# A change to a kernel

A Trainium2 kernel in Tile for eight cores. Each change is traced through the code before it is run; then its result is given, and at the end why.

## The inputs

From the reference program:

~~~python
kernel_name = 'mk_adj_resnorm_d4_adj_r2_62e921'
~~~

The reference program's inputs, by name, type and shape, before any split over the cores:

~~~text
x: bfloat16 [64, 128, 128]
adj: bfloat16 [64, 128, 128]
L0_gnn_Wq: bfloat16 [128, 128]
L0_gnn_Wk: bfloat16 [128, 128]
L0_gnn_Wv: bfloat16 [128, 128]
L1_gnn_W_l: bfloat16 [128, 128]
L1_gnn_W_r: bfloat16 [128, 128]
L1_gnn_w_attn: bfloat16 [16]
L2_gnn_W1: bfloat16 [256, 128]
L2_gnn_b1: bfloat16 [128]
L2_gnn_W2: bfloat16 [128, 128]
L2_gnn_b2: bfloat16 [128]
L2_gnn_gamma: bfloat16 [128]
L2_gnn_beta: bfloat16 [128]
L3_gnn_weight: bfloat16 [128, 128]
L3_gnn_bias: bfloat16 [128]
~~~

## The kernel

This version passes the check below.

~~~python
import numpy as np
import concourse.bass as bass
from concourse import mybir
from concourse.libnrt import PhysicalAddress, get_dma_mask_from_physical, logical_to_physical_core_id
FP32 = mybir.dt.float32
BF16 = mybir.dt.bfloat16
FP16 = mybir.dt.float16
AF = mybir.ActivationFunctionType
ALU = mybir.AluOpType
AX = mybir.AxisListType
G = 8
P = 128
NCH = 10
E = NCH * P
PIECES = [(0, 512), (512, 512), (1024, 256)]
BIG = -1.0e30
EPS = 1e-5
SLOPE = 0.2
def input_shard_spec():
    ax = ("core_a", "core_b", "hbm")
    return {"x": (ax, None, None), "adj": (ax, None, None)}
def kernel(tc, ins, outs):
    nc = tc.nc
    out = outs[0]
    nc.scalar.preload_act_table_set("natural_log_exp_and_others")
    with (
        tc.sbuf_pool(name="const", bufs=1) as cp,
        tc.sbuf_pool(name="keep", bufs=1) as kp,
        tc.psum_pool(name="pzx", bufs=2) as pzx,
        tc.psum_pool(name="pzy", bufs=1) as pzy,
        tc.psum_pool(name="pss", bufs=1) as pss,
        tc.psum_pool(name="pmy", bufs=2) as pmy,
    ):
      x4 = kp.tile([P, G, P], BF16, name="x4")
      with tc.sbuf_pool(name="work", bufs=2) as wp, tc.sbuf_pool(name="big", bufs=1) as bp, tc.sbuf_pool(name="w3", bufs=3) as w3, tc.sbuf_pool(name="w4", bufs=4) as w4:
        X = kp.tile([P, G, P], BF16, name="X")
        A = kp.tile([P, G, P], BF16, name="A")
        adj = ins["adj"].rearrange("g i j -> i g j")
        xin = ins["x"].rearrange("g n h -> n g h")
        def load(name, shape, src, eng):
            t = cp.tile(shape, BF16, name=name)
            eng.dma_start(out=t[:], in_=src)
            return t
        nc.sync.dma_start(out=A[:, 0:4, :], in_=adj[:, 0:4, :])
        nc.scalar.dma_start(out=X[:, 0:4, :], in_=xin[:, 0:4, :])
        Wq = load("Wq", [P, P], ins["L0_gnn_Wq"][:, :], nc.sync)
        Wk = load("Wk", [P, P], ins["L0_gnn_Wk"][:, :], nc.scalar)
        Wv = load("Wv", [P, P], ins["L0_gnn_Wv"][:, :], nc.sync)
        nc.sync.dma_start(out=A[:, 4:8, :], in_=adj[:, 4:8, :])
        nc.scalar.dma_start(out=X[:, 4:8, :], in_=xin[:, 4:8, :])
        Wl = load("Wl", [P, P], ins["L1_gnn_W_l"][:, :], nc.sync)
        Wr = load("Wr", [P, P], ins["L1_gnn_W_r"][:, :], nc.sync)
        rows = cp.tile([1, 6, P], BF16, name="rows")
        nc.sync.dma_start(out=rows[:, 5, 0:16], in_=ins["L1_gnn_w_attn"][:].unsqueeze(0))
        W1 = load("W1", [P, 2, P], ins["L2_gnn_W1"].rearrange("(a h) k -> h a k", a=2), nc.sync)
        W2 = load("W2", [P, P], ins["L2_gnn_W2"][:, :], nc.sync)
        for k, nm in enumerate(["L2_gnn_b1", "L2_gnn_b2", "L2_gnn_gamma", "L2_gnn_beta", "L3_gnn_bias"]):
            nc.sync.dma_start(out=rows[:, k, :], in_=ins[nm][:].unsqueeze(0))
        W3 = load("W3", [P, P], ins["L3_gnn_weight"][:, :], nc.sync)
        ones = cp.tile([P, P], BF16, name="ones")
        nc.vector.memset(ones[:], 1.0)
        ident = cp.tile([P, P], BF16, name="ident")
        nc.gpsimd.affine_select(out=ident[:], in_=ones[:], pattern=[[-1, P]], compare_op=ALU.is_equal, fill=0.0, base=0, channel_multiplier=1)
        U = cp.tile([P, P], BF16, name="U")
        nc.gpsimd.affine_select(out=U[:], in_=ones[:], pattern=[[1, P]], compare_op=ALU.is_gt, fill=0.0, base=0, channel_multiplier=-1)
        iota = cp.tile([P, E + 2], FP16, name="iota")
        nc.gpsimd.iota(iota[:], pattern=[[1, E + 2]], base=0, channel_multiplier=0, allow_small_or_imprecise_dtypes=True)
        icol = cp.tile([P, 1], BF16, name="icol")
        nc.gpsimd.iota(icol[:], pattern=[[1, 1]], base=1, channel_multiplier=1, allow_small_or_imprecise_dtypes=True)
        blk = cp.tile([P, 32], BF16, name="blk")
        nc.gpsimd.affine_select(out=blk[:], in_=ones[:, 0:32], pattern=[[-16, 32]], compare_op=ALU.is_ge, fill=0.0, base=0, channel_multiplier=1)
        nc.gpsimd.affine_select(out=blk[:], in_=blk[:], pattern=[[16, 32]], compare_op=ALU.is_ge, fill=0.0, base=15, channel_multiplier=-1)
        epsc = cp.tile([P, 1], FP32, name="epsc")
        nc.vector.memset(epsc[:], EPS)
        one_c = cp.tile([P, 1], FP32, name="one_c")
        nc.vector.memset(one_c[:], 1.0)
        ones16 = cp.tile([P, 1], BF16, name="ones16")
        nc.vector.memset(ones16[:], 1.0)
        C = cp.tile([P, P], BF16, name="C")
        nc.vector.tensor_scalar(out=C[:], in0=ident[:], scalar1=-1.0 / P, scalar2=None, op0=ALU.add)
        icolp = cp.tile([P, 32], BF16, name="icolp")
        icoln = cp.tile([P, 32], BF16, name="icoln")
        def mm(o, l, r, start=True, stop=True, **kw):
            nc.tensor.matmul(o, lhsT=l, rhs=r, start=start, stop=stop, **kw)
        Mqk = cp.tile([P, P], BF16, name="Mqk")
        WvTC = cp.tile([P, P], BF16, name="WvTC")
        WlrT = cp.tile([P, 2, P], BF16, name="WlrT")
        colsf = cp.tile([P, 8], FP32, name="colsf")
        W2c = cp.tile([P, P], BF16, name="W2c")
        W3c = cp.tile([P, P], BF16, name="W3c")
        gC = cp.tile([P, P], BF16, name="gC")
        b2c = cp.tile([P, 1], FP32, name="b2c")
        bg = cp.tile([P, 2], BF16, name="bg")
        rows2 = cp.tile([2, P], BF16, name="rows2")
        biasC = cp.tile([1, P], BF16, name="biasC")
        b1row = cp.tile([1, 2, P], BF16, name="b1row")
        wblk = cp.tile([P, 32], BF16, name="wblk")
        wblk8 = cp.tile([P, 32], BF16, name="wblk8")
        Wsl = cp.tile([P, 32], BF16, name="Wsl")
        def prep0():
            wps = pzy.tile([P, 512], FP32, name="zy")
            mm(wps[:, 0:128], Wq[:], Wk[:])
            nc.scalar.copy(out=Mqk[:], in_=wps[:, 0:128])
            mm(wps[:, 128:256], Wv[:], C[:])
            nc.scalar.copy(out=WvTC[:], in_=wps[:, 128:256])
        def prep1():
            wps = pzy.tile([P, 512], FP32, name="zy")
            mm(wps[:, 0:128], Wl[:], ident[:])
            mm(wps[:, 128:256], Wr[:], ident[:])
            nc.scalar.copy(out=WlrT[:].rearrange("p a b -> p (a b)"), in_=wps[:, 0:256])
            nc.gpsimd.tensor_copy(out=icolp[:], in_=icol[:].to_broadcast([P, 32]))
            nc.gpsimd.tensor_scalar(out=icoln[:], in0=icolp[:], scalar1=-1.0, scalar2=None, op0=ALU.mult)
            wex = cp.tile([1, 8, 16], BF16, name="wex")
            nc.gpsimd.tensor_copy(out=wex[:], in_=rows[:, 5, 0:16].unsqueeze(1).to_broadcast([1, 8, 16]))
            mm(wps[:, 256:257], wex[:].rearrange("o h f -> o (h f)"), ones[0:1, 0:1])
            nc.vector.tensor_copy(out=colsf[:, 5:6], in_=wps[:, 256:257])
            nc.vector.tensor_scalar(out=wblk[:], in0=blk[:], scalar1=colsf[:, 5:6], scalar2=None, op0=ALU.mult)
            nc.vector.tensor_scalar(out=wblk8[:], in0=wblk[:], scalar1=1.0 - SLOPE, scalar2=None, op0=ALU.mult)
            mm(wps[:, 288:320], Wl[:], wblk[:])
            nc.vector.tensor_scalar(out=Wsl[:], in0=wps[:, 288:320], scalar1=SLOPE, scalar2=None, op0=ALU.mult)
        def prep2():
            for src, dst in ((W2, W2c), (W3, W3c)):
                m = cp.tile([P, 1], FP32, name="wm")
                nc.vector.tensor_reduce(out=m[:], in_=src[:], axis=AX.X, op=ALU.add)
                nc.vector.tensor_scalar(out=m[:], in0=m[:], scalar1=1.0 / P, scalar2=None, op0=ALU.mult)
                nc.vector.tensor_scalar(out=dst[:], in0=src[:], scalar1=m[:], scalar2=None, op0=ALU.subtract)
            rps = pzy.tile([P, 512], FP32, name="zy")
            for k in (1, 2, 3):
                mm(rps[:, 300 + k : 301 + k], rows[:, k, :], ones[0:1, 0:1])
            nc.vector.tensor_copy(out=colsf[:, 1:4], in_=rps[:, 301:304])
            cb = cp.tile([P, 2], BF16, name="cb")
            nc.vector.tensor_copy(out=cb[:, 0:1], in_=rps[:, 301:302])
            mm(rps[:, 308:309], rows[:, 4, :], ones[0:1, 0:1])
            nc.vector.tensor_copy(out=cb[:, 1:2], in_=rps[:, 308:309])
            nc.vector.tensor_scalar(out=gC[:], in0=C[:], scalar1=colsf[:, 2:3], scalar2=None, op0=ALU.mult)
            mm(rps[:, 310:311], C[:], cb[:, 0:1])
            nc.vector.tensor_copy(out=b2c[:], in_=rps[:, 310:311])
            nc.vector.tensor_copy(out=bg[:, 0:1], in_=colsf[:, 3:4])
            nc.vector.tensor_tensor(out=bg[:, 1:2], in0=b2c[:], in1=colsf[:, 2:3], op=ALU.mult)
            mm(rps[0:2, 0:128], bg[:], C[:])
            nc.vector.tensor_copy(out=rows2[:], in_=rps[0:2, 0:128])
            mm(rps[0:1, 128:256], cb[:, 1:2], C[:])
            nc.vector.tensor_copy(out=biasC[:], in_=rps[0:1, 128:256])
            nc.vector.memset(b1row[:], 0.0)
            nc.vector.tensor_copy(out=b1row[:, 0, :], in_=rows[:, 0, :])
        deg = cp.tile([P, G], FP32, name="deg")
        degb = cp.tile([P, G], BF16, name="degb")
        lo = cp.tile([P, G], FP32, name="lo")
        hi = cp.tile([P, G], FP32, name="hi")
        him1 = cp.tile([P, G], FP32, name="him1")
        half = cp.tile([P, G], FP32, name="half")
        nmid = cp.tile([P, G], FP32, name="nmid")
        dn = cp.tile([P, G], FP32, name="dn")
        R = kp.tile([P, G, P], FP16, name="R")
        x1 = kp.tile([P, G, P], BF16, name="x1")
        x2 = kp.tile([P, G, P], BF16, name="x2")
        x3 = kp.tile([P, G, P], BF16, name="x3")
        AnT = kp.tile([P, G, P], BF16, name="AnT")
        SI, SJ, SIT = [None] * G, [None] * G, [None] * G
        scale = float(P) ** -0.5
        def zx(shape=(P, 4, P), dt=FP32):
            return pzx.tile(list(shape), dt, name="zx")
        def zy(shape=(P, 4, P), dt=FP32):
            return pzy.tile(list(shape), dt, name="zy")
        def sct(i, n):
            return pss.tile([P, n], FP32, name=f"sc{i}")
        def sm(shape, dt=FP32):
            return pmy.tile(list(shape), dt, name="my")
        def flat(ap):
            return ap.rearrange("p a b -> p (a b)")
        def evac(eng, o, i):
            if eng == "act":
                nc.scalar.copy(out=o, in_=i)
            else:
                nc.vector.tensor_copy(out=o, in_=i)
        def rsqrt_act(t, src, n, bias):
            nc.scalar.activation(out=t, in_=src, func=AF.Ln, bias=bias, scale=1.0 / n)
            nc.scalar.activation(out=t, in_=t, func=AF.Exp, scale=-0.5)
        def ln_graph(y, dst):
            sq = wp.tile([P, P], BF16, name="sq")
            ss = w4.tile([P, 1], FP32, name="ss")
            nc.scalar.activation(out=sq[:], in_=y, func=AF.Square, accum_out=ss[:])
            rsqrt_act(ss[:], ss[:], P, epsc[:])
            nc.vector.tensor_scalar(out=dst, in0=y, scalar1=ss[:], scalar2=None, op0=ALU.mult)
        def transpose4(src, name, m):
            ps = m([P, 4, P], BF16)
            for k in range(4):
                nc.tensor.transpose(ps[:, k, :], src[:, k, :], ident[:])
            t = wp.tile([P, 4, P], BF16, name=name)
            evac("act", t[:], ps[:])
            return t
        def degrees(q):
            s = slice(4 * q, 4 * q + 4)
            nc.vector.tensor_reduce(out=deg[:, s], in_=A[:, s, :], axis=AX.X, op=ALU.add)
            nc.vector.tensor_copy(out=degb[:, s], in_=deg[:, s])
            lops = zy([P, 4])
            mm(lops[:, 0:4], U[:], degb[:, s])
            nc.vector.tensor_copy(out=lo[:, s], in_=lops[:, 0:4])
            nc.vector.tensor_tensor(out=hi[:, s], in0=lo[:, s], in1=deg[:, s], op=ALU.add)
            nc.vector.tensor_scalar(out=him1[:, s], in0=hi[:, s], scalar1=-1.0, scalar2=None, op0=ALU.add)
            if True:
                nc.vector.tensor_scalar(out=half[:, s], in0=deg[:, s], scalar1=0.5, scalar2=None, op0=ALU.mult)
                nc.vector.scalar_tensor_tensor(out=nmid[:, s], in0=lo[:, s], scalar=-1.0, in1=half[:, s], op0=ALU.mult, op1=ALU.subtract)
                nc.vector.tensor_scalar(out=nmid[:, s], in0=nmid[:, s], scalar1=0.5, scalar2=None, op0=ALU.add)
            nc.scalar.activation(out=dn[:, s], in_=deg[:, s], func=AF.Ln, bias=one_c[:], scale=1.0)
            nc.scalar.activation(out=dn[:, s], in_=dn[:, s], func=AF.Exp, scale=-0.5)
        def structure(g, z):
            t = wp.tile([P, E], FP16, name="sit_t")
            si = kp.tile([P, E], BF16, name=f"SI{g}")
            nc.scalar.activation(out=t[:], in_=iota[:, 0:E], func=AF.Abs, bias=nmid[:, g : g + 1])
            nc.vector.tensor_scalar(out=si[:], in0=t[:], scalar1=half[:, g : g + 1], scalar2=None, op0=ALU.is_lt)
            cum = wp.tile([P, P], FP16, name="cum")
            nc.vector.tensor_tensor_scan(out=cum[:], data0=A[:, g, :], data1=A[:, g, :], initial=lo[:, g : g + 1], op0=ALU.add, op1=ALU.bypass)
            nc.vector.tensor_tensor(out=R[:, g, :], in0=cum[:], in1=A[:, g, :], op=ALU.mult)
            ie = pss.tile([P, NCH], FP32, name=f"sc{g % 3}") if g < 4 else sm([P, NCH])
            for c in range(NCH):
                mm(ie[:, c : c + 1], si[:, c * P : (c + 1) * P], icol[:])
            ies = kp.tile([P, NCH], FP32, name=f"ies{g}")
            nc.scalar.copy(out=ies[:], in_=ie[:, 0:NCH])
            sit = kp.tile([P, NCH, P], BF16, name=f"SIT{g}")
            for c in range(NCH):
                nc.gpsimd.tensor_scalar(out=sit[:, c, :], in0=iota[:, 1 : P + 1], scalar1=ies[:, c : c + 1], scalar2=None, op0=ALU.is_equal)
            yield
            sj = kp.tile([P, E], BF16, name=f"SJ{g}")
            for (o, w) in PIECES:
                ps = flat(z()[:])
                mm(ps[:, 0:w], R[:, g, :], si[:, o : o + w])
                nc.vector.tensor_tensor(out=sj[:, o : o + w], in0=ps[:, 0:w], in1=iota[:, o + 1 : o + w + 1], op=ALU.is_equal)
                yield
            SI[g], SJ[g], SIT[g] = si, sj, sit
        def layer0(q, z, m):
            g0 = 4 * q
            mbias = wp.tile([P, 4, P], BF16, name="mbias")
            nc.vector.tensor_scalar(out=mbias[:], in0=A[:, g0 : g0 + 4, :], scalar1=0.0, scalar2=BIG, op0=ALU.is_equal, op1=ALU.mult)
            xT = transpose4(X[:, g0 : g0 + 4, :], "xT", m)
            yield
            tps = z()
            mm(flat(tps[:]), Mqk[:], flat(xT[:]))
            TT = wp.tile([P, 4, P], BF16, name="TT")
            evac("act", TT[:], tps[:])
            yield
            lps = z()
            for k in range(4):
                mm(lps[:, k, :], TT[:, k, :], xT[:, k, :])
            em = wp.tile([P, 4, P], FP32, name="em")
            nc.vector.scalar_tensor_tensor(out=em[:], in0=lps[:], scalar=scale, in1=mbias[:], op0=ALU.mult, op1=ALU.add)
            mx = wp.tile([P, 4], FP32, name="mx")
            nc.vector.tensor_reduce(out=mx[:], in_=em[:], axis=AX.X, op=ALU.max, negate=True)
            yield
            pe = wp.tile([P, 4, P], BF16, name="pe")
            sm = wp.tile([P, 4], FP32, name="sm")
            for k in range(4):
                nc.scalar.activation(out=pe[:, k, :], in_=em[:, k, :], func=AF.Exp, bias=mx[:, k : k + 1], accum_out=sm[:, k : k + 1])
            nc.vector.reciprocal(out=sm[:], in_=sm[:])
            yield
            pr = wp.tile([P, 4, P], BF16, name="pr")
            for k in range(4):
                nc.vector.scalar_tensor_tensor(out=pr[:, k, :], in0=pe[:, k, :], scalar=sm[:, k : k + 1], in1=A[:, g0 + k, :], op0=ALU.mult, op1=ALU.add)
            yield
            pT = transpose4(pr, "pT", m)
            yield
            px = z()
            for k in range(4):
                mm(px[:, k, :], X[:, g0 + k, :], pT[:, k, :])
            pxT = wp.tile([P, 4, P], BF16, name="pxT")
            evac("act", pxT[:], px[:])
            yield
            y = z()
            for k in range(4):
                mm(y[:, k, :], pxT[:, k, :], WvTC[:], True, False)
                mm(y[:, k, :], xT[:, k, :], C[:], False, True)
            sq = wp.tile([P, P], BF16, name="sq")
            ss = wp.tile([P, 4], FP32, name="ss0")
            for k in range(4):
                nc.scalar.activation(out=sq[:], in_=y[:, k, :], func=AF.Square, accum_out=ss[:, k : k + 1])
            rsqrt_act(ss[:], ss[:], P, epsc[:])
            for k in range(4):
                nc.vector.tensor_scalar(out=x1[:, g0 + k, :], in0=y[:, k, :], scalar1=ss[:, k : k + 1], scalar2=None, op0=ALU.mult)
            yield
        GLR, PEXP = {}, {}
        def layer1_scores(q, z_, m):
            g0 = 4 * q
            xT = transpose4(x1[:, g0 : g0 + 4, :], "x1T", m)
            yield
            Glr = wp.tile([P, 4, 2, P], BF16, name="Glr")
            for k2 in range(2):
                ps = z_((P, 2, 2, P))
                for k in range(2):
                    mm(flat(ps[:, k]), xT[:, 2 * k2 + k, :], flat(WlrT[:]))
                evac("act", Glr[:, 2 * k2 : 2 * k2 + 2], ps[:])
                yield
            GLR[q] = Glr
            sl_ps = m([P, 4, 32])
            for k in range(4):
                mm(sl_ps[:, k, :], xT[:, k, :], Wsl[:])
            sl = wp.tile([P, 4, 32], BF16, name="sl")
            evac("act", sl[:], sl_ps[:])
            reset = bp.tile([P, E + 1], BF16, name="reset")
            nc.gpsimd.memset(reset[:, 0:1], 0.0)
            nc.gpsimd.memset(reset[:, E : E + 1], 0.0)
            scs = [sct(i, 512) for i in range(3)]
            for (o, w), ps in zip([(1, 512), (513, 512), (1025, 255)], scs):
                for k in range(4):
                    mm(ps[32 * k : 32 * k + 32, 0:w], icolp[:], SI[g0 + k][:, o : o + w], True, False, tile_position=(0, 32 * k))
                for k in range(4):
                    mm(ps[32 * k : 32 * k + 32, 0:w], icoln[:], SI[g0 + k][:, o - 1 : o + w - 1], False, True, tile_position=(0, 32 * k))
                nc.vector.tensor_scalar(out=reset[:, o : o + w], in0=ps[:, 0:w], scalar1=0.0, scalar2=BIG, op0=ALU.not_equal, op1=ALU.mult)
                yield
            mrun = bp.tile([P, E], FP32, name="mrun")
            def score(p, lz):
                (o, w), sc = PIECES[p], scs[p]
                for k in range(4):
                    mm(sc[32 * k : 32 * k + 32, 0:w], sl[:, k, :], SJ[g0 + k][:, o : o + w], True, False, tile_position=(0, 32 * k))
                for k in range(4):
                    mm(sc[32 * k : 32 * k + 32, 0:w], wblk8[:], lz[:, k, 0:w], False, True, tile_position=(0, 32 * k))
                init = -1.0e30 if o == 0 else mrun[:, o - 1 : o]
                nc.vector.tensor_tensor_scan(out=mrun[:, o : o + w], data0=reset[:, o : o + w], data1=sc[:, 0:w], initial=init, op0=ALU.add, op1=ALU.max)
            pend = None
            for p, (o, w) in enumerate(PIECES):
                lz = wp.tile([P, 4, 512], BF16, name="lz")
                for k in range(4):
                    g = g0 + k
                    z = flat(z_()[:])
                    mm(z[:, 0:w], Glr[:, k, 1, :], SI[g][:, o : o + w], True, False)
                    mm(z[:, 0:w], Glr[:, k, 0, :], SJ[g][:, o : o + w], False, True)
                    nc.scalar.activation(out=lz[:, k, 0:w], in_=z[:, 0:w], func=AF.Relu)
                    if k == 1 and pend:
                        score(*pend)
                    yield
                pend = (p, lz)
            score(*pend)
            yield
            nc.vector.tensor_tensor_scan(out=mrun[:, ::-1], data0=reset[:, E:0:-1], data1=mrun[:, ::-1], initial=-1.0e30, op0=ALU.add, op1=ALU.max)
            yield
            pexp = wp.tile([P, E], BF16, name="pexp")
            for (o, w), sc in zip(PIECES, scs):
                nc.vector.tensor_tensor(out=mrun[:, o : o + w], in0=sc[:, 0:w], in1=mrun[:, o : o + w], op=ALU.subtract)
                nc.scalar.activation(out=pexp[:, o : o + w], in_=mrun[:, o : o + w], func=AF.Exp)
            PEXP[q] = pexp
            yield
        def stream(q):
            g0 = 4 * q
            Glr, pexp = GLR[q], PEXP[q]
            V = bp.tile([P, 4, NCH, 136], BF16, name="V")
            for (c0, n) in [(0, 8), (8, 2)]:
                ps = zx((P, 8, P), BF16)
                for c in range(n):
                    nc.tensor.transpose(ps[:, c, :], pexp[:, (c0 + c) * P : (c0 + c + 1) * P], ident[:])
                nc.vector.tensor_copy(
                    out=V[:, :, c0 : c0 + n, 128:136],
                    in_=ps[:, 0:n, :].rearrange("p c (g h) -> p g c h", g=4)[:, :, :, 0:8],
                )
                yield
            hs, sqs, sitrs, ybs, Hijs = [None] * 4, [None] * 4, [None] * 4, [None] * 4, [None] * 4
            def values(k, p):
                c0, n = [(0, 4), (4, 4), (8, 2)][p]
                ps = zx()
                for c in range(n):
                    mm(ps[:, c, :], SJ[g0 + k][:, (c0 + c) * P : (c0 + c + 1) * P], Glr[:, k, 1, :])
                nc.vector.tensor_tensor(
                    out=V[:, k, c0 : c0 + n, 0:128].rearrange("p c (h f) -> p c h f", h=8),
                    in0=ps[:, 0:n, :].rearrange("p c (h f) -> p c h f", h=8),
                    in1=V[:, k, c0 : c0 + n, 128:136].unsqueeze(3).to_broadcast([P, n, 8, 16]),
                    op=ALU.mult,
                )
            def scatter(k):
                g = g0 + k
                u = sm([P, 136]) if q == 0 else zy([P, 136])
                for c in range(NCH):
                    mm(u[:], SIT[g][:, c, :], V[:, k, c, :], c == 0, c == NCH - 1)
                rd = wp.tile([P, 8], FP32, name="rd")
                nc.vector.reciprocal(out=rd[:], in_=u[:, 128:136])
                r = wp.tile([P, P], BF16, name="r")
                nc.vector.tensor_tensor(out=r[:].rearrange("p (h f) -> p h f", h=8), in0=u[:, 0:128].rearrange("p (h f) -> p h f", h=8), in1=rd[:].unsqueeze(2).to_broadcast([P, 8, 16]), op=ALU.mult)
                r2 = wp.tile([P, P], BF16, name="r2")
                nc.vector.scalar_tensor_tensor(out=r2[:], in0=r[:], scalar=SLOPE, in1=r[:], op0=ALU.mult, op1=ALU.max)
                y1 = wp.tile([P, P], FP32, name="y1")
                nm = wp.tile([P, 1], FP32, name="nm")
                nc.vector.scalar_tensor_tensor(out=y1[:], in0=r2[:], scalar=1.0, in1=x1[:, g, :], op0=ALU.mult, op1=ALU.add, accum_out=nm[:])
                nc.vector.tensor_scalar(out=nm[:], in0=nm[:], scalar1=-1.0 / P, scalar2=None, op0=ALU.mult)
                sq = wp.tile([P, P], BF16, name="sq")
                ss = w4.tile([P, 1], FP32, name="ss")
                nc.scalar.activation(out=sq[:], in_=y1[:], func=AF.Square, bias=nm[:], accum_out=ss[:])
                rsqrt_act(ss[:], ss[:], P, epsc[:])
                nc.vector.tensor_scalar(out=x2[:, g, :], in0=y1[:], scalar1=nm[:], scalar2=ss[:], op0=ALU.add, op1=ALU.mult)
            def hij(k):
                ps = sm([P, 2, P]) if q == 0 else zy([P, 2, P])
                mm(ps[:, 0, :], x2[:, g0 + k, :], ident[:])
                xT = wp.tile([P, P], BF16, name="x2T")
                evac("act", xT[:], ps[:, 0, :])
                mm(flat(ps[:]), xT[:], flat(W1[:]), True, False)
                mm(flat(ps[:]), ones[0:1, :], flat(b1row[:]), False, True)
                Hijs[k] = w3.tile([P, 2, P], BF16, name="Hij")
                evac("act", Hijs[k][:], ps[:])
            def za(k, p):
                g = g0 + k
                o, w = PIECES[p]
                if p == 0:
                    hs[k] = w3.tile([P, E], BF16, name="h")
                z = flat(zx()[:])
                mm(z[:, 0:w], Hijs[k][:, 0, :], SI[g][:, o : o + w], True, False)
                mm(z[:, 0:w], Hijs[k][:, 1, :], SJ[g][:, o : o + w], False, True)
                if q == 1 and p == 1:
                    nc.vector.tensor_scalar(out=hs[k][:, o : o + w], in0=z[:, 0:w], scalar1=0.0, scalar2=None, op0=ALU.max)
                else:
                    nc.scalar.activation(out=hs[k][:, o : o + w], in_=z[:, 0:w], func=AF.Relu)
            def yt(k, p):
                o, w = PIECES[p]
                if p == 0:
                    sqs[k] = w3.tile([P, E], BF16, name="sqT")
                yT = flat(zx()[:]) if q == 0 else sct(p % 2, 512)
                mm(yT[:, 0:w], W2c[:], hs[k][:, o : o + w])
                nc.scalar.activation(out=sqs[k][:, o : o + w], in_=yT[:, 0:w], func=AF.Square, bias=b2c[:])
            def rstd(k):
                var = sm([P, NCH])
                for c in range(NCH):
                    mm(var[:, c : c + 1], sqs[k][:, c * P : (c + 1) * P], ones16[:])
                re = wp.tile([P, NCH], FP32, name="re")
                rsqrt_act(re[:], var[:, 0:NCH], P, epsc[:])
                sitrs[k] = w3.tile([P, NCH, P], BF16, name="sitr")
                nc.gpsimd.tensor_tensor(out=sitrs[k][:], in0=SIT[g0 + k][:], in1=re[:].unsqueeze(2).to_broadcast([P, NCH, P]), op=ALU.mult)
            def yb(k, p):
                c0, n = [(0, 4), (4, 4), (8, 2)][p]
                if p == 0:
                    ybs[k] = w3.tile([P, NCH, P], BF16, name="yb")
                ps = zx() if q == 0 else pss.tile([P, 4, P], FP32, name="sc2")
                for c in range(n):
                    mm(ps[:, c, :], hs[k][:, (c0 + c) * P : (c0 + c + 1) * P], W2c[:])
                evac("act" if p == 1 and q == 0 else "dve", ybs[k][:, c0 : c0 + n, :], ps[:, 0:n, :])
            def agg(k):
                g = g0 + k
                ag = sm([P, P + 1])
                for c in range(NCH):
                    mm(ag[:, 0:P], ybs[k][:, c, :], sitrs[k][:, c, :], c == 0, c == NCH - 1)
                for c in range(NCH):
                    mm(ag[:, P : P + 1], sitrs[k][:, c, :], ones16[:], c == 0, c == NCH - 1)
                dr = wp.tile([P, 2], BF16, name="dr")
                nc.vector.tensor_copy(out=dr[:, 0:1], in_=deg[:, g : g + 1])
                nc.vector.tensor_copy(out=dr[:, 1:2], in_=ag[:, P : P + 1])
                aggT = wp.tile([P, P], BF16, name="aggT")
                evac("act", aggT[:], ag[:, 0:P])
                mm(ag[0:2, 0:P], dr[:], ident[:])
                drow = wp.tile([2, P], BF16, name="drow")
                nc.vector.tensor_copy(out=drow[:], in_=ag[0:2, 0:P])
                y = ag[:, 0:P]
                mm(y, ident[:], x2[:, g, :], True, False)
                mm(y, aggT[:], gC[:], False, False)
                mm(y, drow[:], rows2[:], False, True)
                ln_graph(y, x3[:, g, :])
            def layer3(k):
                g = g0 + k
                px = sm([P, P])[:]
                mm(px, x3[:, g, :], AnT[:, g, :])
                pxT = wp.tile([P, P], BF16, name="px3T")
                evac("act", pxT[:], px)
                y = px
                mm(y, ident[:], x3[:, g, :], True, False)
                mm(y, ones[0:1, :], biasC[:], False, False)
                mm(y, pxT[:], W3c[:], False, True)
                ln_graph(y, x4[:, g, :])
            for step in range(9):
                if 0 <= step - 1 < 4:
                    scatter(step - 1)
                    yield
                for p in range(3):
                    if step < 4:
                        values(step, p)
                    if 0 <= step - 1 < 4 and p == 2:
                        hij(step - 1)
                    if 0 <= step - 2 < 4:
                        za(step - 2, p)
                    if 0 <= step - 3 < 4:
                        yt(step - 3, p)
                        yb(step - 3, p)
                    yield
                if 0 <= step - 3 < 4:
                    rstd(step - 3)
                if 0 <= step - 4 < 4:
                    agg(step - 4)
                    yield
                if 0 <= step - 5 < 4:
                    layer3(step - 5)
                yield
        def norm_adj(q):
            g0 = 4 * q
            B = wp.tile([P, 4, P], BF16, name="Bn")
            nc.gpsimd.tensor_tensor(out=B[:], in0=A[:, g0 : g0 + 4, :], in1=ident[:].unsqueeze(1).to_broadcast([P, 4, P]), op=ALU.add)
            nc.gpsimd.tensor_tensor(out=B[:], in0=B[:], in1=dn[:, g0 : g0 + 4].unsqueeze(2).to_broadcast([P, 4, P]), op=ALU.mult)
            ps = sm([P, 4, P], BF16)
            for k in range(4):
                nc.tensor.transpose(ps[:, k, :], B[:, k, :], ident[:])
            nc.vector.tensor_tensor(out=AnT[:, g0 : g0 + 4, :], in0=ps[:], in1=dn[:, g0 : g0 + 4].unsqueeze(2).to_broadcast([P, 4, P]), op=ALU.mult)
            yield
        def chain(*gens):
            for gg in gens:
                yield from gg
        def call(f, *a):
            f(*a)
            yield
        def run(*pairs):
            live = [list(p) for p in pairs]
            while live:
                for p in list(live):
                    for _ in range(p[1]):
                        try:
                            next(p[0])
                        except StopIteration:
                            live.remove(p)
                            break
        bufs = [nc.dram_tensor(f"gather{q}", [8, 4, P, P], BF16) for q in range(2)]
        def send(cc, q):
            total = 0
            for lg in range(8):
                ps, pd = [logical_to_physical_core_id(c, 0, trn_type="TRN2") for c in (lg, 0)]
                total += bin(get_dma_mask_from_physical(ps, pd)).count("1")
            for arm in tc.SwitchCoreId([mybir.EngineType.Pool, mybir.EngineType.SP], n=256):
                r = arm.logical % 8
                dst = logical_to_physical_core_id(arm.logical - r, arm.node_id_4 & 1, trn_type="TRN2")
                pa = PhysicalAddress.from_phys(dst)
                cc.remote_dma(
                    bufs[q][r].rearrange("g n f -> n g f"),
                    x4[:, 4 * q : 4 * q + 4, :],
                    remote_sem=cc.sems[q],
                    pid=pa.pnc,
                    routing_id=pa.rid,
                    dma_engine_mask=get_dma_mask_from_physical(arm.pa.phys, dst),
                )
                if r == 0:
                    cc.wait_inc(cc.sems[q], total, acquire=[bufs[q][:]])
                    o = out.rearrange("(r q g) n f -> q r (g n f)", r=8, q=2)[q]
                    nc.sync.dma_start(out=o, in_=bufs[q].rearrange("r g n f -> r (g n f)"))
        degrees(0)
        prep0()
        run((layer0(0, zx, sm), 1), (chain(*[structure(g, zy) for g in range(4)], call(prep1)), 2))
        degrees(1)
        run((layer1_scores(0, zx, zx), 2), (chain(layer0(1, zy, sm), call(prep2), *[structure(g, zy) for g in range(4, 8)], norm_adj(0), norm_adj(1)), 2))
        with tc.collective(replica_groups=[list(range(8))], shared_outs=[b[:] for b in bufs], sems=2) as cc:
            run((stream(0), 1), (layer1_scores(1, zy, zy), 1))
            send(cc, 0)
            run((stream(1), 1))
            send(cc, 1)
~~~

## The check

Each version is built for the chip and then run in the instruction-level simulator with its race detector on. The run must end, and the outputs must be finite and agree with the reference within bounds. A version can fail by a data race, a semaphore race, a deadlock, NaN or inf, wrong values, a read of memory that it has not written, or a refusal by the build. The simulator fills memory that was never written with NaN and refuses most reads of bytes that still belong to an earlier tile. Tile gives a tile its slot at its first write; tiles of one tag take their slots in the order in which the code first writes them, while other ready work may be reordered; a deadlock over slots is found when the kernel is built.

## Change 1, to the kernel above

~~~diff
--- before.py
+++ after.py
@@ -26,10 +26,7 @@
     with (
         tc.sbuf_pool(name="const", bufs=1) as cp,
         tc.sbuf_pool(name="keep", bufs=1) as kp,
-        tc.psum_pool(name="pzx", bufs=2) as pzx,
-        tc.psum_pool(name="pzy", bufs=1) as pzy,
-        tc.psum_pool(name="pss", bufs=1) as pss,
-        tc.psum_pool(name="pmy", bufs=2) as pmy,
+        tc.psum_pool(name="psum", bufs=1) as psum,
     ):
       x4 = kp.tile([P, G, P], BF16, name="x4")
       with tc.sbuf_pool(name="work", bufs=2) as wp, tc.sbuf_pool(name="big", bufs=1) as bp, tc.sbuf_pool(name="w3", bufs=3) as w3, tc.sbuf_pool(name="w4", bufs=4) as w4:
@@ -98,13 +95,13 @@
         wblk8 = cp.tile([P, 32], BF16, name="wblk8")
         Wsl = cp.tile([P, 32], BF16, name="Wsl")
         def prep0():
-            wps = pzy.tile([P, 512], FP32, name="zy")
+            wps = sm([P, 512])
             mm(wps[:, 0:128], Wq[:], Wk[:])
             nc.scalar.copy(out=Mqk[:], in_=wps[:, 0:128])
             mm(wps[:, 128:256], Wv[:], C[:])
             nc.scalar.copy(out=WvTC[:], in_=wps[:, 128:256])
         def prep1():
-            wps = pzy.tile([P, 512], FP32, name="zy")
+            wps = sm([P, 512])
             mm(wps[:, 0:128], Wl[:], ident[:])
             mm(wps[:, 128:256], Wr[:], ident[:])
             nc.scalar.copy(out=WlrT[:].rearrange("p a b -> p (a b)"), in_=wps[:, 0:256])
@@ -124,7 +121,7 @@
                 nc.vector.tensor_reduce(out=m[:], in_=src[:], axis=AX.X, op=ALU.add)
                 nc.vector.tensor_scalar(out=m[:], in0=m[:], scalar1=1.0 / P, scalar2=None, op0=ALU.mult)
                 nc.vector.tensor_scalar(out=dst[:], in0=src[:], scalar1=m[:], scalar2=None, op0=ALU.subtract)
-            rps = pzy.tile([P, 512], FP32, name="zy")
+            rps = sm([P, 512])
             for k in (1, 2, 3):
                 mm(rps[:, 300 + k : 301 + k], rows[:, k, :], ones[0:1, 0:1])
             nc.vector.tensor_copy(out=colsf[:, 1:4], in_=rps[:, 301:304])
@@ -158,14 +155,15 @@
         AnT = kp.tile([P, G, P], BF16, name="AnT")
         SI, SJ, SIT = [None] * G, [None] * G, [None] * G
         scale = float(P) ** -0.5
-        def zx(shape=(P, 4, P), dt=FP32):
-            return pzx.tile(list(shape), dt, name="zx")
-        def zy(shape=(P, 4, P), dt=FP32):
-            return pzy.tile(list(shape), dt, name="zy")
-        def sct(i, n):
-            return pss.tile([P, n], FP32, name=f"sc{i}")
-        def sm(shape, dt=FP32):
-            return pmy.tile(list(shape), dt, name="my")
+        class Banks:
+            def __init__(self, *ids):
+                self.ids, self.k = ids, 0
+            def __call__(self, shape=(P, 4, P), dt=FP32):
+                i = self.ids[self.k % len(self.ids)]
+                self.k += 1
+                return psum.tile(list(shape), dt, name=f"bank{i}")
+        zx, zy, sm = Banks(0, 1), Banks(2), Banks(3, 4)
+        scb = Banks(5, 6, 7)
         def flat(ap):
             return ap.rearrange("p a b -> p (a b)")
         def evac(eng, o, i):
@@ -193,7 +191,7 @@
             s = slice(4 * q, 4 * q + 4)
             nc.vector.tensor_reduce(out=deg[:, s], in_=A[:, s, :], axis=AX.X, op=ALU.add)
             nc.vector.tensor_copy(out=degb[:, s], in_=deg[:, s])
-            lops = zy([P, 4])
+            lops = sm([P, 4])
             mm(lops[:, 0:4], U[:], degb[:, s])
             nc.vector.tensor_copy(out=lo[:, s], in_=lops[:, 0:4])
             nc.vector.tensor_tensor(out=hi[:, s], in0=lo[:, s], in1=deg[:, s], op=ALU.add)
@@ -212,7 +210,7 @@
             cum = wp.tile([P, P], FP16, name="cum")
             nc.vector.tensor_tensor_scan(out=cum[:], data0=A[:, g, :], data1=A[:, g, :], initial=lo[:, g : g + 1], op0=ALU.add, op1=ALU.bypass)
             nc.vector.tensor_tensor(out=R[:, g, :], in0=cum[:], in1=A[:, g, :], op=ALU.mult)
-            ie = pss.tile([P, NCH], FP32, name=f"sc{g % 3}") if g < 4 else sm([P, NCH])
+            ie = (scb if g < 4 else sm)([P, NCH])
             for c in range(NCH):
                 mm(ie[:, c : c + 1], si[:, c * P : (c + 1) * P], icol[:])
             ies = kp.tile([P, NCH], FP32, name=f"ies{g}")
@@ -296,9 +294,9 @@
             sl = wp.tile([P, 4, 32], BF16, name="sl")
             evac("act", sl[:], sl_ps[:])
             reset = bp.tile([P, E + 1], BF16, name="reset")
-            nc.gpsimd.memset(reset[:, 0:1], 0.0)
-            nc.gpsimd.memset(reset[:, E : E + 1], 0.0)
-            scs = [sct(i, 512) for i in range(3)]
+            nc.vector.memset(reset[:, 0:1], 0.0)
+            nc.vector.memset(reset[:, E : E + 1], 0.0)
+            scs = [scb([P, 512]) for i in range(3)]
             for (o, w), ps in zip([(1, 512), (513, 512), (1025, 255)], scs):
                 for k in range(4):
                     mm(ps[32 * k : 32 * k + 32, 0:w], icolp[:], SI[g0 + k][:, o : o + w], True, False, tile_position=(0, 32 * k))
@@ -338,12 +336,13 @@
                 nc.scalar.activation(out=pexp[:, o : o + w], in_=mrun[:, o : o + w], func=AF.Exp)
             PEXP[q] = pexp
             yield
-        def stream(q):
-            g0 = 4 * q
-            Glr, pexp = GLR[q], PEXP[q]
-            V = bp.tile([P, 4, NCH, 136], BF16, name="V")
+        bv, bu, bh, bz, by, bb, ba, bl = [Banks(i) for i in (2, 3, 4, 0, 1, 5, 6, 7)]
+        def probs(q):
+            pexp = PEXP[q]
+            V = wp.tile([P, 4, NCH, 136], BF16, name="V")
+            VS[q] = V
             for (c0, n) in [(0, 8), (8, 2)]:
-                ps = zx((P, 8, P), BF16)
+                ps = bv((P, 8, P), BF16)
                 for c in range(n):
                     nc.tensor.transpose(ps[:, c, :], pexp[:, (c0 + c) * P : (c0 + c + 1) * P], ident[:])
                 nc.vector.tensor_copy(
@@ -351,10 +350,14 @@
                     in_=ps[:, 0:n, :].rearrange("p c (g h) -> p g c h", g=4)[:, :, :, 0:8],
                 )
                 yield
+        VS = {}
+        def stream(q):
+            g0 = 4 * q
+            Glr, V = GLR[q], VS[q]
             hs, sqs, sitrs, ybs, Hijs = [None] * 4, [None] * 4, [None] * 4, [None] * 4, [None] * 4
             def values(k, p):
                 c0, n = [(0, 4), (4, 4), (8, 2)][p]
-                ps = zx()
+                ps = bv()
                 for c in range(n):
                     mm(ps[:, c, :], SJ[g0 + k][:, (c0 + c) * P : (c0 + c + 1) * P], Glr[:, k, 1, :])
                 nc.vector.tensor_tensor(
@@ -365,7 +368,7 @@
                 )
             def scatter(k):
                 g = g0 + k
-                u = sm([P, 136]) if q == 0 else zy([P, 136])
+                u = bu([P, 136])
                 for c in range(NCH):
                     mm(u[:], SIT[g][:, c, :], V[:, k, c, :], c == 0, c == NCH - 1)
                 rd = wp.tile([P, 8], FP32, name="rd")
@@ -384,7 +387,7 @@
                 rsqrt_act(ss[:], ss[:], P, epsc[:])
                 nc.vector.tensor_scalar(out=x2[:, g, :], in0=y1[:], scalar1=nm[:], scalar2=ss[:], op0=ALU.add, op1=ALU.mult)
             def hij(k):
-                ps = sm([P, 2, P]) if q == 0 else zy([P, 2, P])
+                ps = bh([P, 2, P])
                 mm(ps[:, 0, :], x2[:, g0 + k, :], ident[:])
                 xT = wp.tile([P, P], BF16, name="x2T")
                 evac("act", xT[:], ps[:, 0, :])
@@ -397,22 +400,20 @@
                 o, w = PIECES[p]
                 if p == 0:
                     hs[k] = w3.tile([P, E], BF16, name="h")
-                z = flat(zx()[:])
+                z = flat(bz()[:])
                 mm(z[:, 0:w], Hijs[k][:, 0, :], SI[g][:, o : o + w], True, False)
                 mm(z[:, 0:w], Hijs[k][:, 1, :], SJ[g][:, o : o + w], False, True)
-                if q == 1 and p == 1:
-                    nc.vector.tensor_scalar(out=hs[k][:, o : o + w], in0=z[:, 0:w], scalar1=0.0, scalar2=None, op0=ALU.max)
-                else:
+                if True:
                     nc.scalar.activation(out=hs[k][:, o : o + w], in_=z[:, 0:w], func=AF.Relu)
             def yt(k, p):
                 o, w = PIECES[p]
                 if p == 0:
                     sqs[k] = w3.tile([P, E], BF16, name="sqT")
-                yT = flat(zx()[:]) if q == 0 else sct(p % 2, 512)
+                yT = flat(by()[:])
                 mm(yT[:, 0:w], W2c[:], hs[k][:, o : o + w])
                 nc.scalar.activation(out=sqs[k][:, o : o + w], in_=yT[:, 0:w], func=AF.Square, bias=b2c[:])
             def rstd(k):
-                var = sm([P, NCH])
+                var = ba([P, NCH])
                 for c in range(NCH):
                     mm(var[:, c : c + 1], sqs[k][:, c * P : (c + 1) * P], ones16[:])
                 re = wp.tile([P, NCH], FP32, name="re")
@@ -423,13 +424,13 @@
                 c0, n = [(0, 4), (4, 4), (8, 2)][p]
                 if p == 0:
                     ybs[k] = w3.tile([P, NCH, P], BF16, name="yb")
-                ps = zx() if q == 0 else pss.tile([P, 4, P], FP32, name="sc2")
+                ps = bb()
                 for c in range(n):
                     mm(ps[:, c, :], hs[k][:, (c0 + c) * P : (c0 + c + 1) * P], W2c[:])
-                evac("act" if p == 1 and q == 0 else "dve", ybs[k][:, c0 : c0 + n, :], ps[:, 0:n, :])
+                evac("dve", ybs[k][:, c0 : c0 + n, :], ps[:, 0:n, :])
             def agg(k):
                 g = g0 + k
-                ag = sm([P, P + 1])
+                ag = ba([P, P + 1])
                 for c in range(NCH):
                     mm(ag[:, 0:P], ybs[k][:, c, :], sitrs[k][:, c, :], c == 0, c == NCH - 1)
                 for c in range(NCH):
@@ -442,44 +443,52 @@
                 mm(ag[0:2, 0:P], dr[:], ident[:])
                 drow = wp.tile([2, P], BF16, name="drow")
                 nc.vector.tensor_copy(out=drow[:], in_=ag[0:2, 0:P])
-                y = ag[:, 0:P]
+                y = bl([P, P])[:]
                 mm(y, ident[:], x2[:, g, :], True, False)
                 mm(y, aggT[:], gC[:], False, False)
                 mm(y, drow[:], rows2[:], False, True)
                 ln_graph(y, x3[:, g, :])
             def layer3(k):
                 g = g0 + k
-                px = sm([P, P])[:]
+                px = bl([P, P])[:]
                 mm(px, x3[:, g, :], AnT[:, g, :])
                 pxT = wp.tile([P, P], BF16, name="px3T")
                 evac("act", pxT[:], px)
-                y = px
+                y = bl([P, P])[:]
                 mm(y, ident[:], x3[:, g, :], True, False)
                 mm(y, ones[0:1, :], biasC[:], False, False)
                 mm(y, pxT[:], W3c[:], False, True)
                 ln_graph(y, x4[:, g, :])
-            for step in range(9):
-                if 0 <= step - 1 < 4:
-                    scatter(step - 1)
+            return values, scatter, hij, za, yt, rstd, yb, agg, layer3
+        def pipeline():
+            fs = [stream(0), None]
+            def f(i, g, *a):
+                fs[g // 4][i](g % 4, *a)
+            for step in range(13):
+                if step == 3:
+                    yield from probs(1)
+                    fs[1] = stream(1)
+                def on(lag):
+                    return 0 <= step - lag < 8
+                for p in range(3):
+                    if on(0):
+                        f(0, step, p)
+                    if on(2):
+                        f(3, step - 2, p)
+                    if on(3):
+                        f(4, step - 3, p)
+                        f(6, step - 3, p)
+                    if p == 0 and on(1):
+                        f(1, step - 1)
+                    if p == 1 and on(4):
+                        f(7, step - 4)
                     yield
-                for p in range(3):
-                    if step < 4:
-                        values(step, p)
-                    if 0 <= step - 1 < 4 and p == 2:
-                        hij(step - 1)
-                    if 0 <= step - 2 < 4:
-                        za(step - 2, p)
-                    if 0 <= step - 3 < 4:
-                        yt(step - 3, p)
-                        yb(step - 3, p)
-                    yield
-                if 0 <= step - 3 < 4:
-                    rstd(step - 3)
-                if 0 <= step - 4 < 4:
-                    agg(step - 4)
-                    yield
-                if 0 <= step - 5 < 4:
-                    layer3(step - 5)
+                if on(1):
+                    f(2, step - 1)
+                if on(3):
+                    f(5, step - 3)
+                if on(5):
+                    f(8, step - 5)
                 yield
         def norm_adj(q):
             g0 = 4 * q
@@ -490,7 +499,6 @@
             for k in range(4):
                 nc.tensor.transpose(ps[:, k, :], B[:, k, :], ident[:])
             nc.vector.tensor_tensor(out=AnT[:, g0 : g0 + 4, :], in0=ps[:], in1=dn[:, g0 : g0 + 4].unsqueeze(2).to_broadcast([P, 4, P]), op=ALU.mult)
-            yield
         def chain(*gens):
             for gg in gens:
                 yield from gg
@@ -530,12 +538,16 @@
                     o = out.rearrange("(r q g) n f -> q r (g n f)", r=8, q=2)[q]
                     nc.sync.dma_start(out=o, in_=bufs[q].rearrange("r g n f -> r (g n f)"))
         degrees(0)
+        degrees(1)
         prep0()
-        run((layer0(0, zx, sm), 1), (chain(*[structure(g, zy) for g in range(4)], call(prep1)), 2))
-        degrees(1)
-        run((layer1_scores(0, zx, zx), 2), (chain(layer0(1, zy, sm), call(prep2), *[structure(g, zy) for g in range(4, 8)], norm_adj(0), norm_adj(1)), 2))
+        run((layer0(0, zx, sm), 1), (chain(*[structure(g, zy) for g in range(4)], call(prep1), call(norm_adj, 0)), 2))
+        run((layer1_scores(0, zx, zx), 1), (layer0(1, sm, sm), 1), (chain(*[structure(g, zy) for g in range(4, 8)], call(norm_adj, 1), call(prep2)), 1))
         with tc.collective(replica_groups=[list(range(8))], shared_outs=[b[:] for b in bufs], sems=2) as cc:
-            run((stream(0), 1), (layer1_scores(1, zy, zy), 1))
+            run((probs(0), 1), (layer1_scores(1, zx, zx), 2))
+            pl = pipeline()
+            for i in range(36):
+                next(pl)
             send(cc, 0)
-            run((stream(1), 1))
+            for _ in pl:
+                pass
             send(cc, 1)
~~~

### Trace

1. Hunks in order.
 - Pools: four PSUM pools become `psum`, bufs=1.
 - `prep0`, `prep1`, `prep2`: their bank comes from `sm`.
 - `Banks`: tags `bank0`..`bank7`, cycled; zx = 0,1, zy = 2, sm = 3,4, scb = 5,6,7.
 - `degrees`, `structure`: `lops` from sm; `ie` from scb or sm.
 - `layer1_scores`: two `reset` memsets go to VectorE; `scs` come from scb.
 - `probs(q)`: split from `stream`; V moves from `big` (bufs 1) to `work` (bufs 2).
 - Stream helpers: fixed banks bv 2, bu 3, bh 4, bz 0, by 1, bb 5, ba 6, bl 7; `za` always uses ScalarE, `yb` always VectorE; final `y` tiles are new bl tiles.
 - `pipeline()`: one 13-step loop over eight graphs, indices 0..8 into the returned tuple.
 - `norm_adj`: loses its yield, called through `call`.
 - Driver: `degrees(1)` earlier, layers regrouped, `for i in range(36): next(pl)` before `send(cc, 0)`.

2. PSUM space. Eight tags at bufs=1 are eight tiles. The largest are `(P, 8, P)` BF16 = 2048 B, `(P, 4, P)` FP32 = 2048 B, `(P, 2, 2, P)` FP32 = 2048 B and `[P, 512]` FP32 = 2048 B. Each fits one 2 KiB bank, and the Trainium skill's page on PSUM gives 8 banks per partition. The space is exactly used.

3. SBUF space, bytes per partition.
 - const: about 11,400 (iota 2564, rows 1536, seven 256-byte weights, W1 512 and the rest).
 - keep: 8×2048 + 24×2560 + small = about 78,400.
 - work, per slot: lz 4096, sit_t 2560, pexp 2560, em 2048, Glr 2048, nine 1024-byte tiles (xT, pT, x1T, mbias, TT, pe, pr, pxT, Bn), V 10,880, and about 3,200 of smaller tiles; about 36,600, doubled 73,200.
 - big: 2562 + 5120 = about 7,700.
 - w3: 3×10,752 = 32,256.
 The sum is about 203,000 against about 208 KiB = 212,992. Roughly 9 KiB remain, so V's second slot fits.

4. Can a bank deadlock? Here that needs a tile whose last access comes, in code order, after the first write of the next tile of its tag.
 - `scs` are the long holders. Four `ie` tiles take banks 5,6,7,5; the scb counter is then 4, so `scs` are banks 6,7,5. The second trio starts at counter 7 and gets 6,7,5 again, written after the first trio's last reads. While a trio lives, the other running code uses banks 0 to 4: structure 4..7 takes `ie` from sm and z from zy, layer0(1), norm_adj(1) and prep2 take sm, probs(0) takes bank 2.
 - `layer3`: px on bank 7 is last read by `evac("act", pxT[:], px)`, before the next bl tile is written. `agg` finishes with `ag` before the next `var` or `ag`.
 - `prep1` and `prep2` run without a yield, so nothing cuts into their tiles.
 No such cycle appears.

5. Are SBUF slots enough in the pipeline? `h` for graph k is written at step k+2 and last read at k+3; `yb` and `sitr` are written at k+3 and read at k+4; `Hij` is written at k+1 and read at k+2. Three slots cover these. Glr and V have two live tiles in two slots.

6. Do new names exist when used? `sm` in `prep0` is a closure, bound before `prep0()` is called. In `layer0`, the local `sm = wp.tile(...)` shadows it, but that function takes its banks through `m` and `z`. `VS[0]` is written by probs(0) before `stream(0)`; `VS[1]` at step 3, before `fs[1] = stream(1)`. `fs[1]` is first used at step 4, by graph 4. `stream` holds no yield any more, so it returns its tuple. `PEXP[1]` comes from the finished `run`.

7. Operands. VectorE may write the `reset` columns in SBUF. ScalarE reads PSUM in `za`. GpSimd still reads only SBUF. `dn` and `deg` are written before `norm_adj` and `agg` use them.

8. Pipeline order for graph 0: values at step 0, scatter and hij at 1, za at 2, yt, yb and rstd at 3, agg at 4 (p = 1), layer3 at 5 after the p loop. Each producer precedes its consumer in code order. For graph 3, layer3 is issued at step 8, after all three p trips.

9. Do 36 `next` calls reach that point? A plain step yields three times in the p loop and once at its end: 4. Step 3 adds `yield from probs(1)`, whose loop `[(0, 8), (8, 2)]` yields twice.
 - Steps 0, 1, 2: 12 yields.
 - Step 3: 2 + 4 = 6, total 18.
 - Steps 4 to 7: 16, total 34.
 - Step 8: p = 0 is yield 35, p = 1 is 36, p = 2 is 37, end of step is 38.
 The 36th `next` stops at step 8, p = 1. The call `f(8, step - 5)` with step - 5 = 3 lies between yields 37 and 38. The constant 36 equals 9 × 4, which omits the two yields of probs(1).

10. What does `send(cc, 0)` read at that point? It issues `x4[:, 4 * q : 4 * q + 4, :]` with q = 0, graphs 0..3. layer3 for graphs 0, 1 and 2 was issued at steps 5, 6 and 7, so those columns have writers. Could anything else have written x4[:, 3, :]? The only writer of x4 is `ln_graph(y, x4[:, g, :])` in layer3, and for g = 3 it comes later in code order, from `for _ in pl`. Tile tracks dependencies by code order, so that later write waits for the DMA's read; it cannot be moved ahead. `x4` sits in the outer `keep` pool at bufs=1, so its bytes held no earlier tile: 128 elements, 256 bytes per partition, were never written.

11. The second send: `send(cc, 1)` follows the exhausted generator, so graphs 4..7 are all written by steps 9 to 12. Only the first send is short.

12. Weighing. Banks, slots, space and operand rules close. The early send is certain on every schedule: the remote DMA for q = 0 reads graph 3's part of x4 before any write to it. So the forecast is a read of never-written memory, met at that DMA.

Verdict before the run: it reads memory that it has not written, or goes out of bounds (chance of passing: 3 in 100).

### Result

The version read memory that it had not written, or went out of bounds.

~~~text
concourse.bass_interp.WorkerFailure: Worker process crashed during simulation: 8 (exit code 1)
Worker 8 raised RuntimeError: Attempt to read data for sbuf tensor x4_104 (id: 6) accessed memory that's partially uninitialized
~~~

## Trying a fix

Steps 9 and 10 found it: the message's "partially uninitialized" `x4_104` is `x4`, read by `send(cc, 0)` after 36 `next` calls, while graph 3's `layer3` needs 38. This repair supplies the two calls that `probs(1)` consumes.

~~~diff
--- before.py
+++ after.py
@@ -546,5 +546,5 @@
             run((probs(0), 1), (layer1_scores(1, zx, zx), 2))
             pl = pipeline()
-            for i in range(36):
+            for i in range(38):
                 next(pl)
             send(cc, 0)
~~~

The 38th `next` runs `f(8, 3)` and stops at the yield that ends step 8, so graphs 0 to 3 of `x4` have writers before the first send. Graphs 4 to 7 still follow it. No tile or slot is added, so the space totals and bank order stand. The remaining risk is a second fault in the later pipeline or the second send, which the early stop hid; no line read suggests one. Chance of passing: 90 in 100.

The patched version passed the check.

The pass confirms that 38 calls put the `layer3` of graph 3 before `send(cc, 0)`, and that no second fault lay behind the early stop in this check; the patched version was not run on a chip. The patch cures the fault, adds no order beyond what the slice needs and gives up no part of the change. The literal 38 still depends on the yields in `pipeline` and `probs`.

## Why change 1 failed

The rule that decides the case is that memory never written may as a rule not be read; it comes from the check, and the missing write comes from the code. Before the change, `run((stream(0), 1), (layer1_scores(1, zy, zy), 1))` exhausted the generator before `send(cc, 0)`, so no count was needed. A chip would be harmed (not run): by the code, the DMA would ship leftover bytes as graph 3, and core 0 would copy them to `out`.

The trace in hindsight. Steps 9 and 10 decided it, and both hold: the count of yields places the stop, and the search for another writer of the slice rules one out. The patched version keeps the banks, slots and operands weighed in steps 2 to 8, and its pass settles those doubts for this check.

To carry over. When a driver advances a generator by a fixed count of `next` calls before sending a buffer, count every yield, nested `yield from` ones included, and confirm that the last write of the sent slice lies before the stopping yield.
